# A change to a kernel

A Trainium2 kernel in raw Bass. Each change is traced through the code before it is run; then its result is given, and at the end why.

## The inputs

From the reference program:

~~~python
kernel_name = 'mk_adaln_ffn_d1_seqx_r4_7113fd'
_drawn_inputs = setup_inputs
def setup_inputs(seed: int=0):
    np.random.seed(seed)
    _w = jnp.asarray
    def _rec_inputs():
        import jax
        import jax.numpy as jnp
        _rk = jax.random.key(seed)
        x = -0.000125 + 0.9999 * jax.random.normal(jax.random.fold_in(_rk, 1), (128, 64, 256), jnp.float32)
        _lenS = 64 - jax.random.randint(jax.random.fold_in(_rk, 7), (128,), 0, max(1, 64 // 4) + 1, jnp.int32)
        _lenS2 = 64 - jax.random.randint(jax.random.fold_in(_rk, 8), (128,), 0, max(1, 64 // 4) + 1, jnp.int32)
        cond_1024 = -0.00493535 + 1.00056 * jax.random.normal(jax.random.fold_in(_rk, 11), (128, 256), jnp.float32)
        return (x, cond_1024)
    x, cond_1024 = _rec_inputs()
    def _L0_cond_setup():
        import jax, jax.numpy as jnp
        import numpy as np
        import math
        N, T, D, H = (64, 128, 256, 256)
        key = jax.random.key(seed)
        k1, k2, k3, k4 = jax.random.split(key, 4)
        x = jax.random.normal(k1, (N, T, D), dtype=jnp.float32)
        h0 = jax.random.normal(k2, (N, H), dtype=jnp.float32)
        Wx = jax.random.normal(k3, (D, H), dtype=jnp.float32) / math.sqrt(D)
        Wh = jax.random.normal(k4, (H, H), dtype=jnp.float32) / math.sqrt(H)
        b = jnp.zeros((H,), dtype=jnp.float32)
        return {'x': x, 'h0': h0, 'Wx': Wx, 'Wh': Wh, 'b': b}
    _L0_cond_all = _L0_cond_setup()
    _L0_cond_in = {k: v for k, v in _L0_cond_all.items() if k in ('Wx', 'Wh', 'b')}
    del _L0_cond_all
    def _L0_ffn_setup():
        import jax, jax.numpy as jnp
        import numpy as np
        B, S, D, E = (2, 512, 256, 8)
        key = jax.random.key(seed)
        ks = jax.random.split(key, 5)
        x = jax.random.normal(ks[0], (B, S, D), dtype=jnp.float32)
        router_w = jax.random.normal(ks[1], (E, D), dtype=jnp.float32) * 0.02
        router_b = jnp.zeros((E,), dtype=jnp.float32)
        expert_w = jax.random.normal(ks[2], (E, D, D), dtype=jnp.float32) * 0.02
        expert_b = jnp.zeros((E, D), dtype=jnp.float32)
        return {'x': x, 'router_w': router_w, 'router_b': router_b, 'expert_w': expert_w, 'expert_b': expert_b}
    _L0_ffn_all = _L0_ffn_setup()
    _L0_ffn_in = {k: v for k, v in _L0_ffn_all.items() if k in ('router_w', 'router_b', 'expert_w', 'expert_b')}
    del _L0_ffn_all
    return {'x': x, 'cond_1024': cond_1024, 'L0_cond_Wx': _L0_cond_in['Wx'], 'L0_cond_Wh': _L0_cond_in['Wh'], 'L0_cond_b': _L0_cond_in['b'], 'L0_ffn_router_w': _L0_ffn_in['router_w'], 'L0_ffn_router_b': _L0_ffn_in['router_b'], 'L0_ffn_expert_w': _L0_ffn_in['expert_w'], 'L0_ffn_expert_b': _L0_ffn_in['expert_b']}
def setup_inputs(seed=0):
    import zlib
    import numpy as np
    out = dict(_drawn_inputs(seed))
    spreads = {'L0_cond_b': (0.0, 0.426),
     'L0_ffn_router_b': (0.0, 0.286),
     'L0_ffn_expert_b': (0.0, 0.457)}
    factors = {'cond_1024': 7.126}
    for name, (base, spread) in spreads.items():
        noise = np.random.default_rng([zlib.crc32(name.encode()), seed]).standard_normal(out[name].shape)
        drawn = base * np.exp(spread * noise) if base else spread * noise
        out[name] = jnp.asarray(drawn.astype(out[name].dtype))
    for name, factor in factors.items():
        out[name] = (out[name] * factor).astype(out[name].dtype)
    return out
~~~

## The kernel

This version passes the check below. Lines that stand in the diff are not repeated here, as marked.

~~~python
from contextlib import ExitStack
import concourse.bass as bass
from concourse import mybir
F32 = mybir.dt.float32
F32R = mybir.dt.float32r
BF16 = mybir.dt.bfloat16
U32 = mybir.dt.uint32
ALU = mybir.AluOpType
ACT = mybir.ActivationFunctionType
AX = mybir.AxisListType
P = 128
T = 64
D = 256
KC = D // P
E = 8
NTOK = P * T
GS = 4
NG = T // GS
GW = GS * P
# ... lines 20 to 27 stand in the diff
RW = 2 * D + 16
NT = NTOK // P + E
ROUND = 8388608.0
RB = 8
RP = 4
def later(i):
    return not (isinstance(i, int) and i == 0)
def adaln_moe_kernel(nc, xT, x, cT, Wx, Wh, b, rwT, rb, weT, be, out):
    ctx = ExitStack()
    with ctx:
        def sb(name, shape, dt=F32):
            return ctx.enter_context(nc.sbuf_tensor(name, shape, dt))
        def ps(name, shape, dt=F32):
            return ctx.enter_context(nc.psum_tensor(name, shape, dt))
        def sem(name):
            return ctx.enter_context(nc.semaphore(name))
        srt = nc.dram_tensor("sorted_rows", [ROWS, RW], F32).ap()
        out_rows = out.rearrange("n t d -> (n t) d")
        wx = sb("wx", [P, KC, D])
        wx_hi = sb("wx_hi", [P, KC, D], F32R)
        wx_lo = sb("wx_lo", [P, KC, D], F32R)
        wh = sb("wh", [P, KC, D])
        bias = sb("bias", [P, KC])
        idr = sb("idr", [P, 2 * LW])
        rb_bc = sb("rb_bc", [P, GS, E])
        we = sb("we", [P, KC, E * D])
        we_hi = [sb(f"we_hi{k}", [P, E * D], F32R) for k in range(KC)]
        we_lo = [sb(f"we_lo{k}", [P, E * D], F32R) for k in range(KC)]
        be2 = sb("be2", [2, E * D])
        be_hi = sb("be_hi", [2, E * D], F32R)
        be_t = sb("be_t", [2, E * D])
        be_parts = sb("be_parts", [2, E * D], F32R)
        ones2 = sb("ones2", [2, P], F32R)
# ... lines 61 to 71 stand in the diff
        h0 = sb("h0", [P, KC, P])
        hT = [sb(f"hT{i}", [P, KC, P]) for i in range(GS)]
        rows = [sb(f"rows{i}", [P, GS, RW]) for i in range(NB)]
        lg = sb("lg", [P, GS, E])
        mx = sb("mx", [P, GS])
        dl = sb("dl", [P, GS, E])
        ex = sb("ex", [P, GS, E])
        sm = sb("sm", [P, GS])
        sf = sb("sf", [P, GS])
# ... lines 81 to 101 stand in the diff
        hs_hi = [sb(f"hs_hi{i}", [P, KC, P], F32R) for i in range(RP)]
        hs_lo = [sb(f"hs_lo{i}", [P, KC, P], F32R) for i in range(RP)]
        pre = [[ps(f"pre{i}{j}", [P, GW]) for j in range(KC)] for i in range(2)]
        ptr = [ps(f"ptr{i}", [P, 512]) for i in range(2)]
        pcn = ps("pcn", [P, 512])
# ... lines 107 to 113 stand in the diff
        wh_in = sem("wh_in")
# ... lines 115 to 120 stand in the diff
        consts = sem("consts")
        g_chain = sem("g_chain")
        pool_go = sem("pool_go")
        v_chain = sem("v_chain")
        w_ready = sem("w_ready")
        split_ready = sem("split_ready")
        wx_done = sem("wx_done")
        pre_ready = sem("pre_ready")
        h_ready = sem("h_ready")
        tr_ready = sem("tr_ready")
        hn_ready = sem("hn_ready")
        d_ready = sem("d_ready")
        e_ready = sem("e_ready")
        oh_ready = sem("oh_ready")
# ... lines 135 to 144 stand in the diff
        tabp_ready = sem("tabp_ready")
        tab_ready = sem("tab_ready")
        t_in = [sem(f"t_in{i}") for i in range(RB)]
        t_tr = [sem(f"t_tr{i}") for i in range(RP)]
        t_hi = [sem(f"t_hi{i}") for i in range(RP)]
        t_lo = [sem(f"t_lo{i}") for i in range(RP)]
        t_y = [sem(f"t_y{i}") for i in range(RP)]
        t_o = [sem(f"t_o{i}") for i in range(RB)]
        t_out = [sem(f"t_out{i}") for i in range(RB)]
# ... lines 154 to 171 stand in the diff
                if later(i):
# ... lines 173 to 199 stand in the diff
                    if later(i):
                        sp.wait_ge(t_o[q], i)
                    sp.dma_start(tile_in[q][:, :], srt[bass.ds(starts[q], P), :]).then_inc(t_in[q], 16)
# ... lines 203 to 208 stand in the diff
            pool.memset(idr[:, 2 * LW - P:2 * LW], 0.0).then_inc(g_chain, 1)
            pool.memset(tri[:, :], 1.0).then_inc(g_chain, 1)
# ... lines 211 to 239 stand in the diff
                    pool.wait_ge(hn_ready, (NB * i + bs + 1) * GS)
                    pool.wait_ge(xn_in[bs], i * 16 + 16)
                    pool.sem_inc(pool_go, 1)
                    for s in range(GS):
                        pool.indirect_dma_start(
                            out=srt[:, :], out_offset=bass.IndirectOffsetOnAxis(ap=slot[bs][:, s:s + 1], axis=0),
                            in_=rows[bs][:, s, :], in_offset=None).then_inc(scat[bs], 16)
            last_token = pool.to_reg(NTOK - 1)
            with pool.Fori(0, NT // RB) as i:
                for q in range(RB):
                    pool.wait_ge(t_o[q], i + 1)
                    pool.sem_inc(pool_go, 1)
                    pool.indirect_dma_start(
                        out=out_rows, out_offset=bass.IndirectOffsetOnAxis(ap=tile_id[q][:, 0:1], axis=0),
                        in_=tile_out[q][:, :], in_offset=None,
                        bounds_check=last_token, oob_is_err=False).then_inc(t_out[q], 16)
            for q in range(RB):
# ... lines 257 to 262 stand in the diff
            act.dma_start(rb_bc[:, :, :], bass.AP(tensor=rb.tensor, offset=rb.offset,
                                                  ap=[[0, P], [0, GS], [1, E]])).then_inc(r_in, 16)
            act.dma_start(be2[:, :], bass.AP(tensor=be.tensor, offset=be.offset,
# ... lines 266 to 271 stand in the diff
                    act.wait_ge(pre_ready, KC * t + j + 1)
                    nc.scalar.activation(hT[s][:, j, :], pre[bs % 2][j][:, s * P:(s + 1) * P], ACT.Tanh,
                                         bias=bias[:, j:j + 1]).then_inc(h_ready, 1)
            def store_h(i, bs, s):
                t = NB * GS * i + GS * bs + s
                if s == 0 and later(i):
                    act.wait_ge(scat[bs], i * (16 * GS))
                act.wait_ge(tr_ready, t + 1)
                nc.scalar.copy(rows[bs][:, s, 0:COL_X], ptr[s % 2][:, 0:COL_X]).then_inc(hn_ready, 1)
            def exps(i, bs):
                act.wait_ge(d_ready, NB * i + bs + 1)
                nc.scalar.activation(ex[:, :, :], dl[:, :, :], ACT.Exp).then_inc(e_ready, 1)
            def body(i):
                for bs in range(NB):
                    last = (i, bs - 1) if bs else (i - 1, NB - 1)
                    for s in range(GS):
                        tanh(i, bs, s)
                        if s:
                            store_h(i, bs, s - 1)
                        elif bs or later(i):
                            store_h(*last, GS - 1)
                        if s == 1 and (bs or later(i)):
                            exps(*last)
            body(0)
            with act.Fori(1, NI) as i:
# ... lines 297 to 303 stand in the diff
                    act.wait_ge(t_tr[qp], n + 1)
                    if q >= RP or later(i):
                        act.wait_ge(t_y[qp], n)
                    nc.scalar.copy(hs_hi[qp][:, :, :].rearrange("p k n -> p (k n)"), pt2[qp][:, 0:D]).then_inc(t_hi[qp], 1)
# ... lines 308 to 316 stand in the diff
            dve.wait_ge(wx_in, 16)
            V.tensor_copy(wx_hi[:, :, :], wx[:, :, :]).then_inc(w_ready, 1)
            dve.wait_ge(w_ready, 1)
            V.tensor_tensor(wx_lo[:, :, :], wx[:, :, :], wx_hi[:, :, :].bitcast(F32), ALU.subtract).then_inc(w_ready, 1)
# ... lines 321 to 334 stand in the diff
                    return a[:, :].rearrange("p (s o) -> p s o", o=1).to_broadcast([P, GS, E])
                dve.wait_ge(hn_ready, (g + 1) * GS)
                V.tensor_tensor(lg[:, :, :], rows[bs][:, :, COL_L:COL_L + E], rb_bc[:, :, :], ALU.add).then_inc(v_chain, 1)
                dve.wait_ge(v_chain, c + 1)
                V.reduce_max(mx[:, :], lg[:, :, :], AX.X).then_inc(v_chain, 1)
                dve.wait_ge(v_chain, c + 2)
                V.tensor_tensor(dl[:, :, :], lg[:, :, :], over_e(mx), ALU.subtract).then_inc(d_ready, 1)
                dve.wait_ge(d_ready, g + 1)
                V.scalar_tensor_tensor(out=ea[:, :, :], in0=dl[:, :, :], scalar=0.0, in1=e_m8[:, :, :],
                                       op0=ALU.is_ge, op1=ALU.mult).then_inc(v_chain, 1)
# ... lines 345 to 374 stand in the diff
                V.reciprocal(rows[bs][:, :, COL_W], sm[:, :])
                V.tensor_copy(rows[bs][:, :, COL_ID].bitcast(U32), ids[:, bass.ds(g * GS, GS)]).then_inc(slots_ready, 1)
            def body(i, last=False):
                for bs in range(NB):
                    if bs or later(i):
# ... lines 380 to 419 stand in the diff
                ins.then_inc(h_chain, 1)
# ... lines 421 to 444 stand in the diff
                    dve.wait_ge(t_y[qp], n)
                dve.wait_ge(t_hi[qp], n + 1)
                V.tensor_tensor(hs_lo[qp][:, :, :].rearrange("p k n -> p (k n)"), pt2[qp][:, 0:D],
                                hs_hi[qp][:, :, :].rearrange("p k n -> p (k n)").bitcast(F32),
                                ALU.subtract).then_inc(t_lo[qp], 1)
            def tiles(i):
                low_parts(i, 0)
                for q in range(RB):
                    if q + 1 < RB:
                        low_parts(i, q + 1)
                    qp, n = q % RP, RB // RP * i + q // RP
                    if later(i):
                        dve.wait_ge(t_out[q], i * 16)
                    dve.wait_ge(t_y[qp], n + 1)
                    V.tensor_copy(tile_id[q][:, :], tile_in[q][:, COL_ID:COL_ID + 1].bitcast(U32))
                    V.scalar_tensor_tensor(out=tile_out[q][:, :], in0=py[qp][:, 0:D],
                                           scalar=tile_in[q][:, COL_W:COL_W + 1],
                                           in1=tile_in[q][:, COL_X:COL_X + D],
                                           op0=ALU.mult, op1=ALU.add).then_inc(t_o[q], 1)
            tiles(0)
            with dve.Fori(1, NT // RB) as i:
                tiles(i)
# ... lines 467 to 472 stand in the diff
                mm(pre[ring][j][:, :], wx_hi[:, k, cols], x_hi[ring][:, k, :], start=(k == 0), stop=False, skip_group_check=True)
                mm(pre[ring][j][:, :], wx_lo[:, k, cols], x_hi[ring][:, k, :], start=False, stop=False, skip_group_check=True)
                last = mm(pre[ring][j][:, :], wx_hi[:, k, cols], x_lo[ring][:, k, :], start=False, stop=False, skip_group_check=True)
                if s == GS - 1:
                    last.then_inc(wx_done, 1)
            def recur(i, bs, s, first=False):
                t = NB * GS * i + GS * bs + s
                old = h0 if first else hT[(s - 1) % GS]
                for j in range(KC):
                    for k in range(KC):
                        if j == 0 and not first:
                            pe.wait_ge(h_ready, KC * t - 1 + k)
                        last = mm(pre[bs % 2][j][:, s * P:(s + 1) * P], wh[:, k, j * P:(j + 1) * P], old[:, k, :],
                                  start=False, stop=(k == KC - 1), skip_group_check=True)
                    last.then_inc(pre_ready, 1)
            def after(i, bs, s):
                t = NB * GS * i + GS * bs + s
                if later(i) or bs or s > 1:
                    pe.wait_ge(hn_ready, t - 1)
                for k in range(KC):
                    last = mm(ptr[s % 2][:, k * P:k * P + LW], hT[s][:, k, :], idr[:, k * LW:(k + 1) * LW],
# ... lines 494 to 522 stand in the diff
            body(0)
            with pe.Fori(1, NI - 1) as i:
                body(i)
            body(NI - 1, last=True)
# ... lines 527 to 538 stand in the diff
                qp, n = q % RP, RB // RP * i + q // RP
                pe.wait_ge(t_in[q], i * 16 + 16)
                if q >= RP or later(i):
                    pe.wait_ge(t_lo[qp], n)
                for k in range(KC):
                    last = nc.tensor.transpose(pt2[qp][:, k * P:(k + 1) * P], tile_in[q][:, k * LW:k * LW + P], idr[:, 0:P])
                last.then_inc(t_tr[qp], 1)
            def product(i, q, at):
                qp, n = q % RP, RB // RP * i + q // RP
                cols = bass.ds(at, D)
                if q >= RP:
                    pe.wait_ge(t_o[q - RP], i + 1)
                elif later(i):
                    pe.wait_ge(t_o[q + RP], i)
                mm(py[qp][:, 0:D], ones2[:, :], be_parts[:, cols], start=True, stop=False, skip_group_check=True)
                pe.wait_ge(t_hi[qp], n + 1)
                for k in range(KC):
                    mm(py[qp][:, 0:D], hs_hi[qp][:, k, :], we_hi[k][:, cols], start=False, stop=False, skip_group_check=True)
                    mm(py[qp][:, 0:D], hs_hi[qp][:, k, :], we_lo[k][:, cols], start=False, stop=False, skip_group_check=True)
                pe.wait_ge(t_lo[qp], n + 1)
                for k in range(KC):
                    last = mm(py[qp][:, 0:D], hs_lo[qp][:, k, :], we_hi[k][:, cols], start=False, stop=(k == KC - 1),
                              skip_group_check=True)
                last.then_inc(t_y[qp], 1)
            def tiles(i):
                matrix_at = column(pe, 1, i, (E - 1) * D)
                turn(i, 0)
                for q in range(RB):
                    if q + 1 < RB:
                        turn(i, q + 1)
                    product(i, q, matrix_at[q])
            tiles(0)
            with pe.Fori(1, NT // RB) as i:
                tiles(i)
def kernel(x, cond_1024, L0_cond_Wx, L0_cond_Wh, L0_cond_b, L0_ffn_router_w, L0_ffn_router_b, L0_ffn_expert_w,
           L0_ffn_expert_b):
    import numpy as np
    import concourse.bacc as bacc
    from concourse.bass_utils import run_bass_kernel_spmd
    def chunks(a):
        a = np.asarray(a)
        return np.ascontiguousarray(a.reshape(KC, P, -1).transpose(1, 0, 2).reshape(P, -1))
    x = np.ascontiguousarray(x)
    xT = np.ascontiguousarray(x.reshape(P, NG, GS, KC, P).transpose(1, 4, 3, 2, 0).reshape(NG, P, KC * GW))
    arrays = {
        "xT": xT,
        "x": x,
        "cT": chunks(np.asarray(cond_1024).T),
        "Wx": chunks(L0_cond_Wx),
        "Wh": chunks(L0_cond_Wh),
        "b": chunks(np.asarray(L0_cond_b).reshape(D, 1)),
        "rwT": chunks(np.asarray(L0_ffn_router_w).T),
        "rb": np.ascontiguousarray(L0_ffn_router_b).reshape(1, E),
        "weT": chunks(np.asarray(L0_ffn_expert_w).transpose(2, 0, 1).reshape(D, E * D)),
        "be": np.ascontiguousarray(L0_ffn_expert_b).reshape(1, E * D),
    }
    nc = bacc.Bacc("TRN2", target_bir_lowering=False, num_devices=1)
    args = [nc.dram_tensor(n, a.shape, mybir.dt.from_np(a.dtype), kind="ExternalInput").ap() for n, a in arrays.items()]
    out = nc.dram_tensor("out", (P, T, D), F32, kind="ExternalOutput").ap()
    adaln_moe_kernel(nc, *args, out)
    r = run_bass_kernel_spmd(nc, [arrays], core_ids=[0])
    return r.results[0]["out"]
~~~

## The check

Each version is built for the chip and then run in the instruction-level simulator with its race detector on. The run must end, and the outputs must be finite and agree with the reference within bounds. A version can fail by a data race, a semaphore race, a deadlock, NaN or inf, wrong values, a read of memory that it has not written, or a refusal by the build. The simulator fills memory that was never written with NaN and refuses most reads of bytes that still belong to an earlier tile.

## Change 1, to the kernel above

~~~diff
--- before.py
+++ after.py
@@ -20,8 +20,7 @@
 NB = 4
 NI = NG // NB
 CAP = NTOK + P
-FILL0 = E * CAP
-ROWS = FILL0 + P
+ROWS = E * CAP
 LW = P + E
 COL_L, COL_H1, COL_X = P, LW, LW + P
 COL_W, COL_ID = COL_X + D, COL_X + D + 1
@@ -61,11 +60,14 @@
         tri = sb("tri", [P, P], BF16)
         ones = sb("ones", [P, P], BF16)
         e_m8 = sb("e_m8", [P, GS, E])
-        e_cap = sb("e_cap", [P, GS, E])
         pid = sb("pid", [P, 1])
-        tile_row = sb("tile_row", [P, E])
+        tile_back = sb("tile_back", [P, 1])
+        e_tiles = sb("e_tiles", [P, E])
+        ones_f = sb("ones_f", [P, P])
+        warm = sb("warm", [P, KC])
         sgn = sb("sgn", [2, 1])
         ids = sb("ids", [P, T], U32)
+        x_first = sb("x_first", [P, KC, GW])
         xg = [sb(f"xg{i}", [P, KC, GW]) for i in range(2)]
         x_hi = [sb(f"x_hi{i}", [P, KC, GW], F32R) for i in range(2)]
         x_lo = [sb(f"x_lo{i}", [P, KC, GW], F32R) for i in range(2)]
@@ -81,21 +83,22 @@
         ea = sb("ea", [P, GS, E])
         ei = sb("ei", [P, GS])
         oh = sb("oh", [P, GS, E], BF16)
-        cum = [sb(f"cum{i}", [P, GS, E], BF16) for i in range(2)]
-        rk = sb("rk", [P, GS, E])
+        oh_sum = sb("oh_sum", [P, E])
+        cum = sb("cum", [P, E])
         rs = sb("rs", [P, GS, E])
         slot = [sb(f"slot{i}", [P, GS], U32) for i in range(NB)]
         filler = sb("filler", [P, RW])
-        fill_at = sb("fill_at", [1, E], U32)
         frac = sb("frac", [P, E])
         scan = [sb(f"scan{i}", [P, E // 2 + E]) for i in range(4)]
         cex = sb("cex", [P, E])
         inl = sb("inl", [P, E])
         inr = sb("inr", [P, E])
+        back = sb("back", [P, E])
         at_row = sb("at_row", [P, E])
         prod = sb("prod", [P, E])
-        tc = [sb(f"tc{i}", [P, 1]) for i in range(4)]
-        tab = sb("tab", [1, 2, P], U32)
+        inl_sum = sb("inl_sum", [P, 1])
+        tile_cols = sb("tile_cols", [P, 2])
+        tab = sb("tab", [2, NT], U32)
         tile_in = [sb(f"tile_in{i}", [P, RW]) for i in range(RB)]
         tile_id = [sb(f"tile_id{i}", [P, 1], U32) for i in range(RB)]
         tile_out = [sb(f"tile_out{i}", [P, D]) for i in range(RB)]
@@ -107,7 +110,7 @@
         prk = ps("prk", [P, 512])
         p_rank = prk[:, 0:GS * E].rearrange("p (s e) -> p s e", s=GS)
         p_cnt = pcn[:, 64:64 + E]
-        p_tab = pcn[0:1, 128:128 + 2 * P].rearrange("p (a n) -> p a n", a=2)
+        p_tab = pcn[0:2, 128:128 + NT]
         py = [pre[0][0], pre[0][1], pre[1][0], pre[1][1]]
         pt2 = [ptr[0], ptr[1], pcn, prk]
         wx_in = sem("wx_in")
@@ -115,6 +118,8 @@
         b_in = sem("b_in")
         r_in = sem("r_in")
         be_in = sem("be_in")
+        x_first_in = sem("x_first_in")
+        x_rest_in = sem("x_rest_in")
         we_in = sem("we_in")
         xg_in = [sem(f"xg_in{i}") for i in range(2)]
         xn_in = [sem(f"xn_in{i}") for i in range(NB)]
@@ -135,10 +140,10 @@
         rank_ready = sem("rank_ready")
         slots_ready = sem("slots_ready")
         scat = [sem(f"scat{i}") for i in range(NB)]
-        cum_last = sem("cum_last")
+        cum_ready = sem("cum_ready")
         cnt_ready = sem("cnt_ready")
-        fill_ready = sem("fill_ready")
-        filled = [sem(f"filled{i}") for i in range(E + 1)]
+        filled = sem("filled")
+        we_ready = sem("we_ready")
         hi_ready = sem("hi_ready")
         h_chain = sem("h_chain")
         tabc_ready = sem("tabc_ready")
@@ -154,18 +159,13 @@
         block = ctx.enter_context(nc.Block())
         def column(eng, n, i, most):
             return nc.values_load_multi_w_load_instructions(
-                tab[0:1, n, bass.ds(i * RB, RB)], engines=[eng.engine], min_val=0, max_val=most,
+                tab[n:n + 1, bass.ds(i * RB, RB)], engines=[eng.engine], min_val=0, max_val=most,
                 skip_runtime_bounds_check_because="the table holds nothing else")[1]
-        def fill_behind(eng, first):
-            eng.wait_ge(fill_ready, 1)
-            for e in range(first, E, 2):
-                start = eng.value_load(fill_at[0:1, e:e + 1], min_val=0, max_val=FILL0 - P)
-                eng.dma_start(srt[bass.ds(start, P), :], filler[:, :]).then_inc(filled[e], 16)
         @block.sync
         def _(sp):
             def load_group(i, bs):
-                if later(i) or bs > 1:
-                    sp.wait_ge(split_ready, NB * i + bs - 1)
+                if later(i) or bs > 2:
+                    sp.wait_ge(split_ready, NB * i + bs - 2)
                 sp.dma_start(xg[bs % 2][:, :, :].rearrange("p k n -> p (k n)"),
                              xT[NB * i + bs, :, :]).then_inc(xg_in[bs % 2], 16)
             def load_rows(i, bs):
@@ -173,27 +173,28 @@
                     sp.wait_ge(scat[bs], i * (16 * GS))
                 sp.dma_start(rows[bs][:, :, COL_X:COL_X + D],
                              x[:, bass.ds((NB * i + bs) * GS, GS), :]).then_inc(xn_in[bs], 16)
-            sp.dma_start(wx[:, :, :].rearrange("p k n -> p (k n)"), Wx).then_inc(wx_in, 16)
-            load_group(0, 0)
+            first = xT[0, :, :].rearrange("p (k n) -> p k n", k=KC)
+            sp.dma_start(x_first[:, :, 0:P], first[:, :, 0:P]).then_inc(x_first_in, 16)
             sp.dma_start(h0[:, :, :].rearrange("p k n -> p (k n)"), cT).then_inc(wh_in, 16)
+            sp.dma_start(x_first[:, :, P:GW], first[:, :, P:GW]).then_inc(x_rest_in, 16)
             load_group(0, 1)
             load_rows(0, 0)
             def body(i):
                 for bs in range(0 if later(i) else 2, NB):
                     load_group(i, bs)
                     load_rows(*((i, bs - 1) if bs else (i - 1, NB - 1)))
+                    if not later(i):
+                        sp.wait_ge(consts, 1)
+                        for e in range((bs - 2) * E // 2, (bs - 1) * E // 2):
+                            sp.dma_start(srt[e * CAP:e * CAP + P, :], filler[:, :]).then_inc(filled, 16)
             body(0)
-            sp.wait_ge(consts, 1)
-            sp.dma_start(srt[FILL0:ROWS, :], filler[:, :]).then_inc(filled[E], 16)
             with sp.Fori(1, NI) as i:
                 body(i)
             load_rows(NI - 1, NB - 1)
-            fill_behind(sp, 0)
+            sp.wait_ge(filled, 16 * E)
             sp.wait_ge(tab_ready, 1)
             for bs in range(NB):
                 sp.wait_ge(scat[bs], NI * 16 * GS)
-            for e in range(E + 1):
-                sp.wait_ge(filled[e], 16)
             def tiles(i):
                 starts = column(sp, 0, i, ROWS - P)
                 for q in range(RB):
@@ -203,6 +204,7 @@
             tiles(0)
             with sp.Fori(1, NT // RB) as i:
                 tiles(i)
+        WE_PARTS = 2
         @block.gpsimd
         def _(pool):
             pool.memset(idr[:, 0:P], 0.0).then_inc(g_chain, 1)
@@ -211,29 +213,42 @@
             pool.memset(filler[:, :], 0.0).then_inc(g_chain, 1)
             pool.memset(ones[:, :], 1.0)
             pool.memset(ones2[:, :].bitcast(F32), 1.0)
-            pool.memset(cum[0][:, 0, :], 0.0)
+            pool.memset(ones_f[:, :], 1.0)
             for bs in range(NB):
                 pool.memset(rows[bs][:, :, COL_ID + 1:RW], 0.0)
             pool.iota(e_m8[:, :, :], pattern=[[0, GS], [1, E]], base=-E, channel_multiplier=0,
                       allow_small_or_imprecise_dtypes=True)
-            pool.iota(e_cap[:, :, :], pattern=[[0, GS], [CAP, E]], base=0, channel_multiplier=0,
+            pool.iota(cum[:, :], pattern=[[CAP // P, E]], base=1, channel_multiplier=0,
                       allow_small_or_imprecise_dtypes=True)
+            pool.iota(e_tiles[:, :], pattern=[[CAP // P, E]], base=1, channel_multiplier=0,
+                      allow_small_or_imprecise_dtypes=True).then_inc(g_chain, 1)
             pool.iota(pid[:, :], pattern=[[0, 1]], base=0, channel_multiplier=1,
                       allow_small_or_imprecise_dtypes=True)
             pool.iota(sgn[:, :], pattern=[[0, 1]], base=1, channel_multiplier=-2,
                       allow_small_or_imprecise_dtypes=True)
-            pool.iota(tile_row[:, :], pattern=[[CAP, E]], base=-FILL0, channel_multiplier=P,
+            pool.iota(tile_back[:, :], pattern=[[0, 1]], base=-P, channel_multiplier=-P,
                       allow_small_or_imprecise_dtypes=True)
             for a in scan:
                 pool.memset(a[:, 0:E // 2], 0.0)
             pool.iota(ids[:, :], pattern=[[1, T]], base=0, channel_multiplier=T)
-            pool.wait_ge(g_chain, 4)
+            pool.wait_ge(g_chain, 5)
+            pool.tensor_scalar(e_tiles[:, :], e_tiles[:, :], (P - 1) / (2.0 * P), None, ALU.subtract)
             pool.iota(filler[:, COL_ID:COL_ID + 1].bitcast(U32), pattern=[[0, 1]], base=NTOK, channel_multiplier=0)
             for at in (0, 2 * LW - P):
                 pool.affine_select(out=idr[:, at:at + P], in_=idr[:, at:at + P], compare_op=ALU.not_equal, fill=1.0,
                                    base=0, pattern=[[-1, P]], channel_multiplier=1)
             pool.affine_select(out=tri[:, :], in_=tri[:, :], compare_op=ALU.is_gt, fill=0.0,
                                base=0, pattern=[[1, P]], channel_multiplier=-1).then_inc(consts, 1)
+            pool.wait_ge(we_in, 16)
+            for k in range(KC):
+                for n in range(WE_PARTS):
+                    cols = slice(n * (E * D // WE_PARTS), (n + 1) * (E * D // WE_PARTS))
+                    pool.tensor_copy(we_hi[k][:, cols], we[:, k, cols]).then_inc(we_ready, 1)
+                for n in range(WE_PARTS):
+                    cols = slice(n * (E * D // WE_PARTS), (n + 1) * (E * D // WE_PARTS))
+                    pool.wait_ge(we_ready, 2 * WE_PARTS * k + n + 1)
+                    pool.tensor_tensor(we_lo[k][:, cols], we[:, k, cols], we_hi[k][:, cols].bitcast(F32),
+                                       ALU.subtract).then_inc(we_ready, 1)
             with pool.Fori(0, NI) as i:
                 for bs in range(NB):
                     pool.wait_ge(slots_ready, NB * i + bs + 1)
@@ -257,6 +272,7 @@
                 pool.wait_ge(t_out[q], 16 * (NT // RB))
         @block.scalar
         def _(act):
+            act.dma_start(wx[:, :, :].rearrange("p k n -> p (k n)"), Wx).then_inc(wx_in, 16)
             act.dma_start(wh[:, :, :].rearrange("p k n -> p (k n)"), Wh).then_inc(wh_in, 16)
             act.dma_start(bias[:, :], b).then_inc(b_in, 16)
             act.dma_start(idr[:, P:P + KC * E], rwT).then_inc(r_in, 16)
@@ -266,6 +282,7 @@
                                              ap=[[0, 2], [1, E * D]])).then_inc(be_in, 16)
             act.dma_start(we[:, :, :].rearrange("p k m -> p (k m)"), weT).then_inc(we_in, 16)
             act.wait_ge(b_in, 16)
+            nc.scalar.activation(warm[:, :], bias[:, :], ACT.Tanh)
             def tanh(i, bs, s):
                 t = NB * GS * i + GS * bs + s
                 for j in range(KC):
@@ -297,7 +314,6 @@
                 body(i)
             store_h(NI - 1, NB - 1, GS - 1)
             exps(NI - 1, NB - 1)
-            fill_behind(act, 1)
             def tiles(i):
                 for q in range(RB):
                     qp, n = q % RP, RB // RP * i + q // RP
@@ -308,9 +324,8 @@
             tiles(0)
             with act.Fori(1, NT // RB) as i:
                 tiles(i)
-        WE_PARTS = 4
-        CHOOSE = 8
-        RK = CHOOSE + 3
+        CHOOSE = 4
+        RK = CHOOSE + 2
         @block.vector
         def _(dve):
             V = nc.vector
@@ -321,14 +336,14 @@
             def split(i, bs):
                 g = NB * i + bs
                 ring = bs % 2
-                dve.wait_ge(xg_in[ring], (NB // 2 * i + bs // 2 + 1) * 16)
-                if later(i) or bs > 1:
-                    dve.wait_ge(wx_done, g - 1)
+                dve.wait_ge(xg_in[ring], (NB // 2 * i + bs // 2 + ring) * 16)
+                if later(i) or bs > 2:
+                    dve.wait_ge(wx_done, g - 2)
                 V.tensor_copy(x_hi[ring][:, :, :], xg[ring][:, :, :]).then_inc(hi_ready, 1)
-                dve.wait_ge(hi_ready, g + 1)
+                dve.wait_ge(hi_ready, g)
                 V.tensor_tensor(x_lo[ring][:, :, :], xg[ring][:, :, :], x_hi[ring][:, :, :].bitcast(F32),
                                 ALU.subtract).then_inc(split_ready, 1)
-            def route_choose(i, bs):
+            def route_choose(i, bs, last=False):
                 g = NB * i + bs
                 c = RK * g
                 def over_e(a):
@@ -345,30 +360,22 @@
                 dve.wait_ge(v_chain, c + 3)
                 V.tensor_reduce(ei[:, :], ea[:, :, :], AX.X, ALU.min).then_inc(v_chain, 1)
                 dve.wait_ge(v_chain, c + 4)
-                V.tensor_tensor(oh[:, :, :], e_m8[:, :, :], over_e(ei), ALU.is_equal).then_inc(v_chain, 1)
-                dve.wait_ge(v_chain, c + 5)
-                for s in range(1, GS):
-                    add = V.tensor_tensor(cum[bs % 2][:, s, :], cum[bs % 2][:, s - 1, :], oh[:, s - 1, :], ALU.add)
-                    if s < GS - 1:
-                        add.then_inc(v_chain, 1)
-                        dve.wait_ge(v_chain, c + 5 + s)
-                    else:
-                        add.then_inc(oh_ready, 1)
-                        dve.wait_ge(oh_ready, g + 1)
-                V.tensor_tensor(cum[1 - bs % 2][:, 0, :], cum[bs % 2][:, GS - 1, :], oh[:, GS - 1, :],
-                                ALU.add).then_inc(v_chain, 1)
-            def route_place(i, bs):
+                V.tensor_tensor(oh[:, :, :], e_m8[:, :, :], over_e(ei), ALU.is_equal).then_inc(oh_ready, 1)
+                if not last:
+                    dve.wait_ge(oh_ready, g + 1)
+                    V.tensor_reduce(oh_sum[:, :], oh[:, :, :].rearrange("p s e -> p e s"), AX.X, ALU.add)
+            def route_place(i, bs, last=False):
                 g = NB * i + bs
                 c = RK * g + CHOOSE
                 dve.wait_ge(rank_ready, g + 1)
-                V.tensor_tensor(rk[:, :, :], p_rank, e_cap[:, :, :], ALU.add).then_inc(v_chain, 1)
+                V.tensor_tensor(rs[:, :, :], p_rank, oh[:, :, :], ALU.mult).then_inc(v_chain, 1)
+                if not last:
+                    V.tensor_tensor(cum[:, :], cum[:, :], oh_sum[:, :], ALU.add).then_inc(cum_ready, 1)
                 dve.wait_ge(v_chain, c + 1)
-                V.tensor_tensor(rs[:, :, :], rk[:, :, :], oh[:, :, :], ALU.mult).then_inc(v_chain, 1)
-                dve.wait_ge(v_chain, c + 2)
                 V.reduce_sum(sf[:, :], rs[:, :, :], AX.X)
                 dve.wait_ge(e_ready, g + 1)
                 V.reduce_sum(sm[:, :], ex[:, :, :], AX.X).then_inc(v_chain, 1)
-                dve.wait_ge(v_chain, c + 3)
+                dve.wait_ge(v_chain, c + 2)
                 if later(i):
                     dve.wait_ge(scat[bs], i * (16 * GS))
                 V.tensor_copy(slot[bs][:, :], sf[:, :])
@@ -380,40 +387,28 @@
                         before = (i, bs - 1) if bs else (i - 1, NB - 1)
                         route_choose(*before)
                         route_place(*before)
-                    if not later(i):
-                        split_experts(bs)
                     if bs < NB - 2:
                         split(i, bs + 2)
                     elif not last:
                         split(i + 1, bs + 2 - NB)
-            def split_experts(part):
-                if part == 0:
-                    dve.wait_ge(be_in, 16)
-                    dve.wait_ge(consts, 1)
-                    V.tensor_copy(be_hi[:, :], be2[:, :])
-                    V.tensor_scalar(be_t[:, :], be2[:, :], pid[0:2, 0:1], None, ALU.mult).then_inc(w_ready, 1)
-                    dve.wait_ge(w_ready, 3)
-                    V.scalar_tensor_tensor(out=be_parts[:, :], in0=be_hi[:, :].bitcast(F32), scalar=sgn[:, 0:1],
-                                           in1=be_t[:, :], op0=ALU.mult, op1=ALU.add)
-                else:
-                    dve.wait_ge(we_in, 16)
-                    for n in range(WE_PARTS * (part - 1) // (NB - 1), WE_PARTS * part // (NB - 1)):
-                        k, at = divmod(n * (KC * E * D // WE_PARTS), E * D)
-                        cols = slice(at, at + KC * E * D // WE_PARTS)
-                        V.tensor_copy(we_hi[k][:, cols], we[:, k, cols]).then_inc(w_ready, 1)
-                        dve.wait_ge(w_ready, 4 + n)
-                        V.tensor_tensor(we_lo[k][:, cols], we[:, k, cols], we_hi[k][:, cols].bitcast(F32), ALU.subtract)
-            split(0, 0)
+                    if bs == 0 and not later(i):
+                        split_bias()
+            def split_bias():
+                dve.wait_ge(be_in, 16)
+                V.tensor_copy(be_hi[:, :], be2[:, :])
+                V.tensor_scalar(be_t[:, :], be2[:, :], pid[0:2, 0:1], None, ALU.mult).then_inc(w_ready, 1)
+                dve.wait_ge(w_ready, 3)
+                V.scalar_tensor_tensor(out=be_parts[:, :], in0=be_hi[:, :].bitcast(F32), scalar=sgn[:, 0:1],
+                                       in1=be_t[:, :], op0=ALU.mult, op1=ALU.add).then_inc(w_ready, 1)
             split(0, 1)
+            dve.wait_ge(consts, 1)
             dve.wait_ge(r_in, 32)
             body(0)
             with dve.Fori(1, NI - 1) as i:
                 body(i)
             body(NI - 1, last=True)
-            route_choose(NI - 1, NB - 1)
-            route_place(NI - 1, NB - 1)
-            dve.wait_ge(cnt_ready, 1)
-            V.tensor_tensor(fill_at[:, :], p_cnt[0:1, :], e_cap[0:1, 0, :], ALU.add).then_inc(fill_ready, 1)
+            route_choose(NI - 1, NB - 1, last=True)
+            route_place(NI - 1, NB - 1, last=True)
             chain = [0]
             def link(ins):
                 chain[0] += 1
@@ -421,24 +416,26 @@
                 dve.wait_ge(h_chain, chain[0])
             H = E // 2
             whole = [a[:, H:H + E] for a in scan]
-            link(V.tensor_scalar(frac[:, :], p_cnt, 1.0 / P, (P - 1) / (2.0 * P), ALU.mult, ALU.add))
+            dve.wait_ge(cnt_ready, 1)
+            V.tensor_scalar(back[:, :], p_cnt, tile_back[:, 0:1], None, ALU.add)
+            link(V.scalar_tensor_tensor(out=frac[:, :], in0=p_cnt, scalar=1.0 / P, in1=e_tiles[:, :],
+                                        op0=ALU.mult, op1=ALU.subtract))
             link(V.tensor_scalar(whole[0], frac[:, :], ROUND, ROUND, ALU.add, ALU.subtract))
             for n in range(3):
                 link(V.tensor_tensor(whole[n + 1], whole[n], scan[n][:, H - (1 << n):H - (1 << n) + E], ALU.add))
             cin = whole[3]
             V.tensor_scalar(inl[:, :], cin, pid[:, 0:1], None, ALU.is_le)
             link(V.tensor_tensor(cex[:, :], cin, whole[0], ALU.subtract))
-            V.reduce_sum(tc[1][:, :], inl[:, :], AX.X)
             V.scalar_tensor_tensor(out=inr[:, :], in0=cex[:, :], scalar=pid[:, 0:1], in1=inl[:, :],
                                    op0=ALU.is_le, op1=ALU.subtract)
-            link(V.scalar_tensor_tensor(out=at_row[:, :], in0=cex[:, :], scalar=float(-P), in1=tile_row[:, :],
+            V.reduce_sum(inl_sum[:, :], inl[:, :], AX.X)
+            link(V.scalar_tensor_tensor(out=at_row[:, :], in0=cex[:, :], scalar=float(P), in1=back[:, :],
                                         op0=ALU.mult, op1=ALU.add))
-            V.tensor_scalar(tc[3][:, :], tc[1][:, :], float(E - 1), float(D), ALU.min, ALU.mult)
+            V.tensor_scalar(tile_cols[:, 1:2], inl_sum[:, :], float(E - 1), float(D), ALU.min, ALU.mult)
             link(V.tensor_tensor(prod[:, :], at_row[:, :], inr[:, :], ALU.mult))
-            link(V.reduce_sum(tc[0][:, :], prod[:, :], AX.X))
-            V.tensor_scalar(tc[2][:, :], tc[0][:, :], float(FILL0), None, ALU.add).then_inc(tabc_ready, 1)
+            V.reduce_sum(tile_cols[:, 0:1], prod[:, :], AX.X).then_inc(tabc_ready, 1)
             dve.wait_ge(tabp_ready, 1)
-            V.tensor_copy(tab[:, :, :], p_tab).then_inc(tab_ready, 1)
+            V.tensor_copy(tab[:, :], p_tab).then_inc(tab_ready, 1)
             def low_parts(i, q):
                 qp, n = q % RP, RB // RP * i + q // RP
                 if q >= RP or later(i):
@@ -467,6 +464,12 @@
         @block.tensor
         def _(pe):
             mm = nc.tensor.matmul
+            def project_first(s):
+                cols = slice(s * P, (s + 1) * P)
+                for j in range(KC):
+                    for k in range(KC):
+                        mm(pre[0][j][:, cols], wx[:, k, j * P:(j + 1) * P], x_first[:, k, cols],
+                           start=(k == 0), stop=False, skip_group_check=True)
             def project(ring, s):
                 j, k = s // KC, s % KC
                 cols = slice(j * P, (j + 1) * P)
@@ -494,29 +497,40 @@
                               start=(k == 0), stop=(k == KC - 1), skip_group_check=True)
                 last.then_inc(tr_ready, 1)
             def rank(i, bs):
-                pe.wait_ge(oh_ready, NB * i + bs + 1)
+                g = NB * i + bs
+                pe.wait_ge(oh_ready, g + 1)
                 mm(p_rank, tri[:, :], oh[:, :, :], start=True, stop=False, skip_group_check=True)
-                mm(p_rank, ones[:, :], cum[bs % 2][:, :, :], start=False, stop=True, skip_group_check=True).then_inc(rank_ready, 1)
+                for s in range(GS - 1):
+                    mm(p_rank[:, s + 1:, :], ones[:, :],
+                       oh[:, s, :].rearrange("p (o e) -> p o e", o=1).to_broadcast([P, GS - 1 - s, E]),
+                       start=False, stop=False, skip_group_check=True)
+                if later(i) or bs:
+                    pe.wait_ge(cum_ready, g)
+                mm(p_rank, ones_f[:, :], cum[:, :].rearrange("p (o e) -> p o e", o=1).to_broadcast([P, GS, E]),
+                   start=False, stop=True, skip_group_check=True).then_inc(rank_ready, 1)
             def body(i, last=False):
                 for bs in range(NB):
                     before = (i, bs - 1) if bs else (i - 1, NB - 1)
                     started = bs > 0 or later(i)
                     for s in range(GS):
                         recur(i, bs, s, first=not started and s == 0)
+                        if not started and s + 1 < GS:
+                            if s == 0:
+                                pe.wait_ge(x_rest_in, 16)
+                            project_first(s + 1)
                         if s:
                             after(i, bs, s - 1)
                         elif started:
                             after(*before, GS - 1)
                         if not (last and bs == NB - 1):
                             if s == 0:
-                                pe.wait_ge(split_ready, NB * i + bs + 2)
+                                pe.wait_ge(split_ready, NB * i + bs + 1)
                             project(1 - bs % 2, s)
-                        if s == 1 and started:
+                        if s == (2 if last and bs == NB - 1 else 1) and started:
                             rank(*before)
-            pe.wait_ge(w_ready, 2)
-            pe.wait_ge(split_ready, 1)
-            for s in range(GS):
-                project(0, s)
+            pe.wait_ge(wx_in, 16)
+            pe.wait_ge(x_first_in, 16)
+            project_first(0)
             pe.wait_ge(wh_in, 32)
             pe.wait_ge(consts, 1)
             pe.wait_ge(r_in, 32)
@@ -527,12 +541,13 @@
             pe.wait_ge(h_ready, KC * T)
             after(NI - 1, NB - 1, GS - 1)
             rank(NI - 1, NB - 1)
-            pe.wait_ge(v_chain, RK * (NG - 1) + CHOOSE)
-            mm(p_cnt, ones[:, :], cum[0][:, 0, :], start=True, stop=True, skip_group_check=True).then_inc(cnt_ready, 1)
+            for s in range(GS):
+                mm(p_cnt, ones[:, :], oh[:, s, :], start=(s == 0), stop=False, skip_group_check=True)
+            mm(p_cnt, ones_f[:, :], cum[:, :], start=False, stop=True, skip_group_check=True).then_inc(cnt_ready, 1)
             pe.wait_ge(tabc_ready, 1)
-            mm(p_tab[:, 0, :], tc[2][:, :], idr[:, 0:P], start=True, stop=True, skip_group_check=True)
-            mm(p_tab[:, 1, :], tc[3][:, :], idr[:, 0:P], start=True, stop=True,
-               skip_group_check=True).then_inc(tabp_ready, 1)
+            mm(p_tab, tile_cols[:, :], idr[:, 0:NT], start=True, stop=True, skip_group_check=True).then_inc(tabp_ready, 1)
+            pe.wait_ge(w_ready, 4)
+            pe.wait_ge(we_ready, 4 * WE_PARTS)
             pe.wait_ge(tab_ready, 1)
             pe.wait_ge(hn_ready, T)
             def turn(i, q):
~~~

### Trace

1. Hunks in order.
 - Constants: `ROWS = E * CAP`; the separate filler tile goes.
 - SBUF: new `tile_back`, `e_tiles`, `ones_f`, `warm`, `x_first`, `oh_sum`, a single F32 `cum`, `back`, `inl_sum`, `tile_cols`, `tab` [2, NT]. `e_cap`, `rk`, `tc`, `fill_at` and `tile_row` go.
 - PSUM: `p_tab` becomes `pcn[0:2, 128:200]`.
 - Semaphores: `x_first_in`, `x_rest_in`, `cum_ready`, one `filled`, `we_ready`.
 - SP: group 0 goes to `x_first`, ring waits shift by one, fillers are written early.
 - Pool: new iotas, and the expert split moves here.
 - ACT: loads `wx`, and runs a warm-up tanh.
 - DVE: shorter routing chain, `oh_sum`, in-place `cum`, new tail.
 - PE: `project_first` into `pre[0][j]`, rank by broadcast matmuls, one table matmul.

2. Ring counts. Group 1 is the first split, so `split_ready`, `hi_ready` and `wx_done` each reach g after group g. `split` waits `hi_ready` g. For g=3 it waits `wx_done` 1, which is group 1, the earlier user of ring 1; for g=15 it waits 13. `load_group` waits `split_ready` g-2. `xg_in`: bs=1 gives 0+0+1=1, bs=2 gives 0+1+0=1, i=1 bs=0 gives 2, i=3 bs=3 gives 6+1+1=8. Ring 1 has 8 loads (groups 1,3,...,15). PE waits `split_ready` g+1 for group g+1. Counts agree.

3. Is `wx_lo` ready for `project`? PE no longer waits `w_ready` 2. The split of group 1 follows `wx_lo` on the FIFO Vector queue and waits `hi_ready`, and PE waits its `split_ready`. Closed.

4. Routing chain. `CHOOSE = 4`: lg, mx, ea, ei. `RK = 6`: rs, then sm. Waits c+1..c+4, then c+1 and c+2 in place, match. At g=15 the base is 90, and the last increment gives 96.

5. Slot arithmetic. `cum` starts at 1+65e, and `ones_f` sums 128 partitions, giving P+e*CAP. `tri` is strictly upper, so a slot is e*CAP+P+rank, at most e*CAP+8319. Rows e*CAP..+127 hold filler. `p_cnt` adds the last group's `oh` to a `cum` that lacks it, giving the end of each expert's rows. `frac` = count/P + 127/256: remainder 0 rounds down, remainder 1 gives 0.504 and rounds up. `at_row` = end - P - P(p - cex). Tiles past the total get start 0, filler rows with id NTOK, dropped by `bounds_check`. Values hold.

6. `cum` across engines. PE waits `cum_ready` g before reading; DVE adds in `route_place(g)` after `rank_ready` g+1. Fifteen increments occur, and rank 15 waits 15. `oh` is rewritten only after `rank_ready`. Closed.

7. `oh_sum` on DVE. Writer: `V.tensor_reduce(oh_sum[:, :], ...)`, with no increment. The next DVE lines are:
 - `dve.wait_ge(rank_ready, g + 1)`
 - rs, with `.then_inc(v_chain, 1)`
 - `V.tensor_tensor(cum[:, :], cum[:, :], oh_sum[:, :], ALU.add)`

 Does any wait cover the reduce? `rank_ready` comes from PE, which waited `oh_ready` g+1 and `cum_ready` g. `oh_ready` is raised by the instruction before the reduce, and `cum_ready` g comes from the previous group. The wait on rs's `v_chain` (c+1) stands after the add. So no semaphore orders write before read, from the first trip (g=0) through g=14. The Trainium skill's VectorE page says DRAIN does not make a same-engine read-after-write safe and a semaphore is one remedy; it also says one intervening DVE op removes the stale read, and rs is one. On silicon it may be benign; a detector that counts semaphores sees an unordered pair. The code elsewhere puts a wait between such pairs: `sf` is covered by sm's `v_chain`, `inl_sum` by the `link` on `at_row`. Left standing.

8. `project_first` against tanh. In body(0), bs=0: `recur(0,0,0)` raises `pre_ready` 1 and 2, then PE waits only `x_rest_in` and runs `project_first(1)` into `pre[0][0]` and `pre[0][1]`, columns 128..255. ACT meanwhile waits `pre_ready` 1 or 2 and reads columns 0..127 of the same banks in `tanh(0,0,0)`. `pre` tiles are [P, 512] F32, exactly one 2 KiB bank each.
 Is there an order? `h_ready` is waited only in `recur(0,0,1)`, after `project_first(1)`. For s=1 and s=2 not even a DMA wait stands between. The former code wrote all four projections before the first `pre_ready`; its later writes to each bank followed the tanh through `h_ready`, 2s+1 for bank j=0 and 2s+2 before j=1. That protection is gone for three steps.
 The Trainium skill's PSUM page says TensorE writing and ScalarE reading one bank and quadrant collide even at disjoint columns. A bank conflict is possible on every run, and likely for j=1, whose tanh begins just when the next projection starts.

9. Does `start=(k == 0)` in `project_first(1)` spoil column block 0? It clears bits, not data, and block 0 has its final value. Block 1 is then written at k=0, added at k=1, and added by recur. Values hold.

10. Pool split. `we_ready` for k=0 reaches 2 after hi parts and 4 after lo; waits 4k+n+1 match; PE waits 8. `g_chain` has five increments. PE waits `w_ready` 4: two from wx, then be_t, then be_parts. Closed.

11. Fillers. Eight DMAs on `filled`, waited as 128 in total, after `consts`. Scatter rows are disjoint from filler rows by step 5. Closed.

12. Table. [P,2] by [P,72] gives [2,72]; `tab[n:n+1, ...]` reads row n, written before `tab_ready`. `tile_cols` column 1 precedes `prod` and `tabc_ready` on DVE. Legal shapes.

13. Space: `x_first` adds 4096 bytes, `ones_f` 512, while `e_cap`, `rk`, the old `tab` and others leave. The large buffers come to roughly 191 KiB against about 208 KiB. Closed.

14. Progress. Rank at s=1 needs `route_choose` of the previous group, whose last `hn_ready` follows `after(*before, GS-1)` at s=0; its `cum_ready` comes from an earlier placement. No cycle is seen.

15. Weighing: arithmetic and counts hold. Two orderings are missing: `project_first` writing banks that tanh is reading, met first, and `oh_sum` read with no semaphore. Both are unordered accesses, so a data race is the forecast. The remaining chance of passing rests on disjoint columns and the intervening DVE op being accepted.

Verdict before the run: it fails with a data race (chance of passing: 36 in 100).

### Result

The version failed with a data race.

~~~text
PsumBankConflict: PSUM bank conflict (core 0): Activation READ(pre00) and the earlier PE WRITE(pre00) both use PSUM bank 0, partitions 0-31, and nothing orders them: the earlier instruction is PE instruction #10 and engine Activation is only synchronized with PE instructions through #6.
Prior Instruction I-1586 :  PE Matmult out=[dt.float32@pre00_set+128:[[512, 128], [1, 128]]] in=[dt.float32@x_first_set+640:[[1024, 128], [1, 128]], dt.float32@wx_set+256:[[512, 128], [1, 128]]] start_tensor_calc=False stop_tensor_calc=False tile_size=(128, 128) tile_position=(0, 0) 
Current Instruction I-495 : ACT Activation wait:S[pre_ready]>=1 out=[dt.float32@hT0_set:[[256, 128], [1, 128]]] in=[dt.float32@pre00_set:[[512, 128], [1, 128]], dt.float32@bias_set:[[2, 128], [1, 1]], 1, 0] func=ActivationFunctionType.Tanh  update:S[h_ready]++1
~~~

## Trying a fix

Step 8 found it: PE #10 is the k=1 matmul of `project_first(1)` into `pre00`, while the tanh waiting `pre_ready` 1 knows PE only through #6. Each later projection needs tanh(s)'s `h_ready` first. Step 7's `oh_sum` read also moves behind rs's `v_chain` wait.

~~~diff
--- before.py
+++ after.py
@@ -370,7 +370,7 @@
                 dve.wait_ge(rank_ready, g + 1)
                 V.tensor_tensor(rs[:, :, :], p_rank, oh[:, :, :], ALU.mult).then_inc(v_chain, 1)
+                dve.wait_ge(v_chain, c + 1)
                 if not last:
                     V.tensor_tensor(cum[:, :], cum[:, :], oh_sum[:, :], ALU.add).then_inc(cum_ready, 1)
-                dve.wait_ge(v_chain, c + 1)
                 V.reduce_sum(sf[:, :], rs[:, :, :], AX.X)
                 dve.wait_ge(e_ready, g + 1)
@@ -518,4 +518,5 @@
                             if s == 0:
                                 pe.wait_ge(x_rest_in, 16)
+                            pe.wait_ge(h_ready, KC * (s + 1))
                             project_first(s + 1)
                         if s:
~~~

The waits `h_ready` 2, 4 and 6 put each later `project_first` behind both tanh reads of the step before. Those tanhs need only `pre_ready` counts already raised and earlier transposes, so no cycle arises. The rs increment follows the `oh_sum` reduce on the same engine, so its wait covers the reduce, and no count changes. The remaining risk is a second fault that the early stop hid, such as in the rank broadcasts or the table tail. Chance of passing: 82 in 100.

The patched version passed the check.

The pass confirms the `h_ready` waits: they cure the bank conflict in the check; the patched version was not run on a chip. They give up part of an overlap, as `project_first(s + 1)` no longer runs beside the tanh of step s. The j=0 projection needs only `h_ready` 2s+1, so waits inside `project_first`, one per j, would order less. The moved `cum` add was not tested alone and is not proven necessary.

## Why change 1 failed

The deciding rule is the Trainium skill's PSUM page: two engines on one bank and quadrant collide even at disjoint columns, with an error and bad data. Before the change, all four projections of group 0 preceded the first `pre_ready`, and later writes to those banks waited `h_ready`. By that page a chip would be exposed whenever the two accesses overlap in time; whether they would overlap on a chip was not run.

The trace in hindsight. Step 8 decided it. It called a conflict "likely for j=1"; the message reports the j=0 bank, which the same step also covers. Recounted: `h_ready` 2s+1 and 2s+2 hold, the chain base 90 and end 96 hold, and the large buffers sum to about 191 KiB.

Step 7's `oh_sum` read is ordered in the patched version: the add now stands after the wait on rs's `v_chain` increment, and rs follows the reduce. Whether the checker would have reported the old order was not run.

To carry over. When matmul writes are moved in among steps whose results another engine accesses, list each write by PSUM bank and 32-partition quadrant, not by columns. Then find the wait that orders it against each access by another engine to the same bank and quadrant.
